# A change to a kernel

A Trainium2 kernel in raw Bass. Each change is traced through the code before it is run; then its result is given, and at the end why.

## The inputs

From the reference program:

~~~python
kernel_name = 'mk_seq_postln_d1_jaxref_r8_b83ff8'
~~~

The reference program's inputs, by name, type and shape:

~~~text
L0_attn_x: float32 [16, 256, 128]
L0_attn_Wq: float32 [128, 128]
L0_attn_bq: float32 [128]
L0_attn_Wk: float32 [128, 128]
L0_attn_bk: float32 [128]
L0_attn_Wv: float32 [128, 128]
L0_attn_bv: float32 [128]
L0_attn_Wo: float32 [128, 128]
L0_attn_bo: float32 [128]
L0_attn_head_mask: float32 [16]
L0_ffn_Wfc_s: float32 [128, 512]
L0_ffn_bfc_s: float32 [512]
L0_ffn_Wproj_s: float32 [512, 128]
L0_ffn_bproj_s: float32 [128]
L0_ffn_Wr: float32 [128, 8]
L0_ffn_Wfc: float32 [8, 128, 512]
L0_ffn_bfc: float32 [8, 512]
L0_ffn_Wproj: float32 [8, 512, 128]
L0_ffn_bproj: float32 [8, 128]
~~~

## The kernel

This version passes the check below. Parts that the changes do not touch are left out, as marked.

~~~python
from contextlib import ExitStack
import concourse.bass as bass
from concourse import mybir
F32 = mybir.dt.float32
BF16 = mybir.dt.bfloat16
ACT = mybir.ActivationFunctionType
ALU = mybir.AluOpType
AX_X = mybir.AxisListType.X
P = 128
D = 128
HEADS = 16
DH = D // HEADS
BATCHES = 16
SEQ = 256
TOKENS = BATCHES * SEQ
TILES = SEQ // P
# ... lines 17 to 20 left out
SCORE_SCALE = float(DH) ** -0.5
ROW_MAX = 6 * DH
FIRST_LOOP, LOOPS = 2, 5
PASSED = [None]
class Batch:
    def __init__(self, u, c, back):
        self.half = u + (c - back) // 2
        self.par = (c - back) % 2
        self.n = self.half * 2 + self.par
        self.fixed = isinstance(u, int)
    def exists(self):
        return not self.fixed or 0 <= self.n < BATCHES
    def since(self, n):
        return not self.fixed or self.n >= n
def wait_first(eng, semaphore, value):
    eng.wait_ge(semaphore, value)
    if not isinstance(value, int):
        eng.sem_inc(PASSED[0], 1)
def run_steps(eng, step):
    for t in range(2 * FIRST_LOOP):
        step(t // 2, t % 2)
    with eng.Fori(FIRST_LOOP, FIRST_LOOP + LOOPS) as u:
        step(u, 0)
        step(u, 1)
    for t in range(2 * (FIRST_LOOP + LOOPS), BATCHES + 3):
        step(t // 2, t % 2)
def build_attention(nc, a):
    ctx = ExitStack()
    with ctx:
        def sb(name, shape, dt=F32):
            return ctx.enter_context(nc.sbuf_tensor(name, shape, dt))
        def ps(name, shape, dt=F32):
            return ctx.enter_context(nc.psum_tensor(name, shape, dt))
        def sem(name):
            return ctx.enter_context(nc.semaphore(name))
# ... lines 56 to 100 left out
        x1_all = a["x1_all"]
# ... lines 102 to 135 left out
        heads_turned = sem("heads_turned")
        heads_evacuated = sem("heads_evacuated")
        xb_made = sem("xb_made")
        y_ready = sem("y_ready")
# ... lines 140 to 146 stand in the diff
            for tile, name in ((wq, "wq_t"), (wk, "wk_t"), (bq, "bq"), (bk, "bk"), (wv, "wv_t"), (wo, "wo_t"),
                               (bv, "bv")):
                sp.dma_start(tile[:], a[name]).then_inc(weights_in, 16)
            sp.dma_start(mask_col[:], a["mask"].unsqueeze(1).to_broadcast([HEADS, DH])).then_inc(weights_in, 16)
            def load_xt(b):
                sp.dma_start(x_t[:, b.par], a["x_t"][:, bass.ds(b.n * SEQ, SEQ)]).then_inc(xt_in[b.par], 16)
            load_xt(Batch(0, 0, 0))
# ... lines 154 to 168 left out
            def load_stacks(b, half):
                heads = slice(half * HALF, (half + 1) * HALF)
# ... lines 171 to 174 left out
            def step(u, c):
                b = Batch(u, c, 2)
                if b.exists():
                    load_max(b, 1)
                b = Batch(u, c, -1)
# ... lines 180 to 183 left out
                b = Batch(u, c, 2)
                if b.exists():
                    if b.since(2):
                        sp.wait_ge(xb_made, b.n - 1)
                    sp.dma_start(x_in[:, b.par], a["x"][bass.ds(b.n * SEQ, SEQ), :].rearrange("(t p) d -> p t d", p=P))\
                      .then_inc(x_loaded[b.par], 16)
                b = Batch(u, c, 0)
# ... lines 191 to 210 left out
                b = Batch(u, c, 1)
                if b.exists():
                    load_max(b, 0)
                b = Batch(u, c, 0)
# ... lines 215 to 219 left out
        def _(pool):
# ... lines 221 to 227 left out
            nc.gpsimd.affine_select(out=ident[:], in_=ident[:], compare_op=ALU.not_equal, fill=1.0, base=0,
                                    pattern=[[-1, P]], channel_multiplier=1).then_inc(consts_made, 1)
            pool.wait_ge(consts_made, 6)
            nc.gpsimd.tensor_copy(ident16[:], ident[:]).then_inc(consts_made, 1)
            def split_max(b, half):
                heads = slice(half * HALF, (half + 1) * HALF)
                largest = row_max[:, heads].rearrange("p h t -> p (h t)")
                rest, parts = max_rest[:, half], max_parts[:, half]
# ... lines 236 to 239 left out
                nc.gpsimd.tensor_scalar(parts[:, 0], largest, 1.0, 1.0, ALU.mult, ALU.mult).then_inc(max_split, 1)
                pool.wait_ge(max_split, done + 1)
                nc.gpsimd.tensor_tensor(rest, largest, parts[:, 0], ALU.subtract).then_inc(max_split, 1)
                wait_first(pool, max_split, done + 2)
                nc.gpsimd.tensor_scalar(parts[:, 1], rest, 1.0, 1.0, ALU.mult, ALU.mult).then_inc(max_split, 1)
                pool.wait_ge(max_split, done + 3)
                nc.gpsimd.tensor_tensor(parts[:, 2], rest, parts[:, 1], ALU.subtract).then_inc(max_split, 1)
            def split_qk(b):
                parts = qk_parts[:, b.par]
# ... lines 249 to 251 left out
                nc.gpsimd.tensor_scalar(parts[:, :, 0], qk[:], 1.0, 1.0, ALU.mult, ALU.mult).then_inc(qk_split, 1)
                pool.wait_ge(qk_split, 4 * b.n + 1)
                nc.gpsimd.tensor_tensor(qk_rest[:], qk[:], parts[:, :, 0], ALU.subtract).then_inc(qk_split, 1)
                wait_first(pool, qk_split, 4 * b.n + 2)
                nc.gpsimd.tensor_scalar(parts[:, :, 1], qk_rest[:], 1.0, 1.0, ALU.mult, ALU.mult).then_inc(qk_split, 1)
                pool.wait_ge(qk_split, 4 * b.n + 3)
                nc.gpsimd.tensor_tensor(parts[:, :, 2], qk_rest[:], parts[:, :, 1], ALU.subtract).then_inc(qk_split, 1)
            def step(u, c):
                b = Batch(u, c, 2)
                if b.exists():
                    split_max(b, 1)
                b = Batch(u, c, 0)
                if b.exists():
                    split_qk(b)
                b = Batch(u, c, 3)
                if b.exists():
# ... lines 268 to 272 left out
                    nc.gpsimd.tensor_tensor(xb[:], x_in[:, b.par], out_bias[:].unsqueeze(1).to_broadcast([P, TILES, D]),
                                            ALU.add).then_inc(xb_made, 1)
                b = Batch(u, c, 1)
                if b.exists():
                    split_max(b, 0)
                b = Batch(u, c, 3)
                if b.exists():
                    wait_first(pool, stats_done, 4 * b.n + 4)
                    if b.since(1):
                        wait_first(pool, x1_made, 2 * b.n)
                    nc.gpsimd.tensor_scalar(var_eps[:], mean_var[:, :, 1], EPS, None, ALU.add).then_inc(scale_done, 1)
                    pool.wait_ge(scale_done, 4 * b.n + 1)
                    nc.gpsimd.tensor_tensor(rstd[:], var_eps[:], minus_half[:], ALU.pow).then_inc(scale_done, 1)
                    pool.wait_ge(scale_done, 4 * b.n + 2)
# ... lines 287 to 292 stand in the diff
            def exp_pair(b, p):
                act.wait_ge(shifted_ready, PAIRS * b.n + p + 1)
                if b.since(1) or p >= 4:
                    act.wait_ge(quad_done, 4 * b.n + p // 2 - 1)
                nc.scalar.activation(probs[:, p % 4], st_ps[:, p % 2], ACT.Exp, scale=SCORE_SCALE).then_inc(exp_done, 1)
            def evacuate_max(b, half):
# ... lines 299 to 302 left out
                nc.scalar.activation(max_t[:, half], misc16[0:rows, 0:P], ACT.Copy).then_inc(max_evacuated, 1)
            def step(u, c):
                b = Batch(u, c, 0)
# ... lines 306 to 312 left out
                now, last = Batch(u, c, 2), Batch(u, c, 3)
# ... lines 314 to 316 left out
                if last.exists():
# ... lines 318 to 320 left out
                    nc.scalar.activation(av[:], av_ps[:], ACT.Copy).then_inc(av_evacuated, 1)
                b = Batch(u, c, 1)
                if b.exists():
# ... lines 324 to 326 left out
                    for s in range(2):
                        to = v_aug[:, b.par, :, s * HALF:(s + 1) * HALF, 16 * s:16 * s + DH]
                        of = misc_ps[:, 0:SEQ].rearrange("p (t s h d) -> p t s h d", t=TILES, s=2, d=DH)[:, :, s]
                        nc.scalar.activation(to, of, ACT.Copy).then_inc(v_evacuated, 1)
# ... lines 331 to 333 left out
                if last.exists():
# ... lines 335 to 337 left out
                    nc.scalar.activation(heads_t[:], misc_ps[:, 0:SEQ], ACT.Copy).then_inc(heads_evacuated, 1)
# ... lines 339 to 348 left out
                if last.exists():
                    act.wait_ge(scale_done, 4 * last.n + 4)
                    for t in range(TILES):
                        tile = last.n * TILES + t
# ... lines 353 to 359 stand in the diff
        def _(dve):
            nc.vector.memset(k_stack[:].rearrange("p b h t -> p (b h t)").bitcast(F32), 0.0).then_inc(k_cleared, 1)
            nc.vector.memset(v_aug[:], 0.0).then_inc(bv_made, 1)
            dve.wait_ge(bv_made, 1)
# ... lines 364 to 366 left out
            nc.vector.tensor_tensor(bv_masked[:], bv[:].to_broadcast([D, P]), mask_col[:].to_broadcast([D, P]), ALU.mult)\
# ... lines 368 to 370 left out
            nc.vector.tensor_tensor(out_bias[:], misc_ps[:, 0:D], bo_row[:], ALU.add).then_inc(bias_made, 1)
# ... lines 372 to 377 left out
            def step(u, c):
                now, last = Batch(u, c, 1), Batch(u, c, 3)
                if now.exists():
                    maxima(now, range(5))
                if last.exists():
# ... lines 383 to 388 left out
                    nc.vector.tensor_tensor(sum_scale[:].rearrange("p (t h) -> p t h", t=TILES),
                                            sum_inv[:].rearrange("p (t h) -> p t h", t=TILES),
                                            mask_row[:].unsqueeze(1).to_broadcast([P, TILES, HEADS]), ALU.mult)\
                      .then_inc(normalised, 1)
                    dve.wait_ge(normalised, 3 * last.n + 2)
                    nc.vector.tensor_tensor(heads_out[:].rearrange("p t (h d) -> p (t h) d", d=DH), blocks[:, :, 0:DH],
                                            sum_scale[:].unsqueeze(2).to_broadcast([P, 2 * HEADS, DH]), ALU.mult)\
# ... lines 396 to 398 left out
                if last.exists():
                    dve.wait_ge(y_ready, last.n + 1)
                    if last.since(1):
                        dve.wait_ge(scale_done, 4 * last.n)
                        dve.wait_ge(x1_made, 2 * last.n)
                    dve.wait_ge(xb_made, last.n + 1)
                    nc.vector.tensor_tensor(z[:], misc_ps[:, 0:SEQ].rearrange("p (t d) -> p t d", d=D), xb[:], ALU.add)\
                      .then_inc(z_made, 1)
                    dve.wait_ge(z_made, last.n + 1)
                    for t in range(TILES):
                        nc.vector.bn_stats(stats[:, t], z[:, t]).then_inc(stats_done, 1)
                    wait_first(dve, stats_done, 4 * last.n + 2)
                    for t in range(TILES):
# ... lines 412 to 420 stand in the diff
            pe.wait_ge(bv_made, 4)
            pe.wait_ge(weights_in, 128)
            nc.tensor.matmul(misc_ps[:, 0:D], bv_masked[:], wo[:], start=True, stop=True).then_inc(bias_ps, 1)
# ... lines 424 to 461 left out
            def step(u, c):
                new, now, late, last = (Batch(u, c, back) for back in range(4))
# ... lines 464 to 536 left out
F16 = mybir.dt.float16
I32 = mybir.dt.int32
U32 = mybir.dt.uint32
EXPERTS = 8
SHARED = EXPERTS
ALL = EXPERTS + 1
HIDDEN = 512
CHUNKS = HIDDEN // P
FC, PROJ = 0, HIDDEN
BOTH = HIDDEN + CHUNKS * D
TOP = 2
TOKEN_TILES = TOKENS // P
GROUP = 4
GROUPS = TOKEN_TILES // GROUP
EARLY_PLACED = 1
EMPTY_TILES = 12
BLOCK = 2 * P
SLOT_BLOCKS = TOP * TOKENS // BLOCK + EXPERTS - 1
SLOT_TILES = 2 * SLOT_BLOCKS
ROW = D + 2
ROW16 = 2 * ROW
TABLE_LEN = -(-(SLOT_BLOCKS + 4) // 4) * 4
GATE, DEST = D, D + 1
NOWHERE = 1 << 20
X_UNIT = 64.0
W_UNIT = 2048.0
UNIT = X_UNIT * W_UNIT
FAR_BELOW = -3.0e38
class Tile:
    def __init__(self, u, c, back, count):
# ... lines 567 to 569 left out
        self.fixed = isinstance(u, int)
    def exists(self):
        return not self.fixed or 0 <= self.n < self.count
    def since(self, n):
        return not self.fixed or self.n >= n
# ... lines 575 to 582 left out
def make_moe_buffers(nc, a, ctx):
    def sb(name, shape, dt=F32):
        return ctx.enter_context(nc.sbuf_tensor(name, shape, dt))
    a["x1_all"] = sb("x1_all", [P, TOKEN_TILES, D])
# ... lines 587 to 599 stand in the diff
    def weights(e):
        sp.dma_start(a["w32"][:, e, FC:FC + HIDDEN], a["w_fc"][:, e]).then_inc(a["moe_weights_in"], 16)
        sp.dma_start(a["w32"][:, e, PROJ:BOTH], a["w_proj"][:, e]).then_inc(a["moe_weights_in"], 16)
    def empty(lo, tiles):
        sp.dma_start(a["slots"][lo].rearrange("(s p) r -> p s r", p=P),
                     a["empty_row"][:].unsqueeze(1).to_broadcast([P, tiles, ROW])).then_inc(a["slots_emptied"], 16)
    after = FIRST_LOOP + LOOPS
    if not isinstance(u, int):
        if c == 0:
            weights(bass.ds(u - FIRST_LOOP, 1))
        else:
            empty(bass.ds((u - FIRST_LOOP) * (EMPTY_TILES * P), EMPTY_TILES * P), EMPTY_TILES)
    elif u >= after:
        step = 2 * (u - after) + c
        if LOOPS + step < ALL:
            weights(slice(LOOPS + step, LOOPS + step + 1))
        lo = (LOOPS + step) * EMPTY_TILES
        if lo < SLOT_TILES:
            hi = min(SLOT_TILES, lo + EMPTY_TILES)
# ... lines 619 to 637 stand in the diff
    pool.wait_ge(a["empty_made"], 1)
    nc.gpsimd.iota(empty[:].bitcast(I32)[:, DEST:DEST + 1], pattern=[[0, 1]], base=NOWHERE, channel_multiplier=0)\
      .then_inc(a["empty_made"], 1)
# ... lines 641 to 655 stand in the diff
    route_tokens(nc, a, dict(x1_all=x1_all, rows1=rows1, rows2=rows2, w32=w32, w16=w16, b32=b32, b16=b16, pick=pick, x16=x16,
                             ident_h=ident_h, slot_at=slot_at, expert_of=expert_of, b_units=b_units))
    shared_expert(nc, a, x1_all, rows1, rows2, w32, w16, b16, pick, x16, slot_at)
    routed_experts(nc, a, w16, b16, pick, ident_h, expert_of, b_units)
    add_and_normalise(nc, a, x1_all)
def place_rows(nc, a, rows1, rows2, slot_at, tiles):
    for t in tiles:
        for k, rows in enumerate((rows1, rows2)):
            nc.gpsimd.indirect_dma_start(out=a["slots"][:, :], out_offset=bass.IndirectOffsetOnAxis(
                ap=slot_at[:, k, t:t + 1], axis=0), in_=rows[:, t], in_offset=None).then_inc(a["rows_placed"], 16)
def shared_fc_bias(nc, h_ps, b16, pick):
    nc.tensor.matmul(h_ps, b16[:, ALL], pick[:], start=True, stop=False)
def fc_matmuls(nc, h_ps, w16, e, x_hi, x_lo, width, onto_bias):
    for c in range(CHUNKS):
# ... lines 670 to 673 left out
        mm = nc.tensor.matmul(to, one_of(w16[:, 1], e, lo, hi), x_hi, start=False,
                              stop=(c == CHUNKS - 1 or not onto_bias))
    return mm
def proj_matmuls(nc, y_ps, w16, b16, pick, e, h_hi, h_lo, width):
    nc.tensor.matmul(y_ps, pick[:, 0, 0:P], one_of(b16, e, 0, D), start=True, stop=False)
    for c in range(CHUNKS):
        lo, hi = PROJ + c * D, PROJ + (c + 1) * D
        units = slice(c * width, c * width + P)
        nc.tensor.matmul(y_ps, h_hi[:, units], one_of(w16[:, 0], e, lo, hi), start=False, stop=False)
        nc.tensor.matmul(y_ps, h_hi[:, units], one_of(w16[:, 1], e, lo, hi), start=False, stop=False)
        mm = nc.tensor.matmul(y_ps, h_lo[:, units], one_of(w16[:, 0], e, lo, hi), start=False, stop=(c == CHUNKS - 1))
    return mm
def one_of(weights, e, lo, hi):
    if isinstance(e, int):
        return weights[:, e, lo:hi]
    return weights[:, bass.ds(e, 1), lo:hi].rearrange("p o c -> p (o c)")
def route_tokens(nc, a, t):
# ... lines 691 to 696 stand in the diff
        def sb(name, shape, dt=F32):
            return ctx.enter_context(nc.sbuf_tensor(name, shape, dt))
        def ps(name, shape, dt=F32):
            return ctx.enter_context(nc.psum_tensor(name, shape, dt))
        def sem(name):
            return ctx.enter_context(nc.semaphore(name))
        TE = [P, TOKEN_TILES, EXPERTS]
# ... lines 704 to 716 stand in the diff
        equal = sb("equal", TE)
        score = sb("score", TE)
        first = sb("first", [P, TOKEN_TILES])
        hot = sb("hot", [P, TOP] + TE[1:])
        chosen = sb("chosen", TE, BF16)
        gap = sb("gap", [P, TOKEN_TILES])
        exp_gap = sb("exp_gap", [P, TOKEN_TILES])
        exp_sum = sb("exp_sum", [P, TOKEN_TILES])
        gate1 = sb("gate1", [P, TOKEN_TILES])
        in_tile = sb("in_tile", ET)
        up_to = sb("up_to", ET)
        filled = sb("filled", ET)
        blocks_of = sb("blocks_of", [P, EXPERTS])
        blocks_up_to = sb("blocks_up_to", [P, EXPERTS])
        block_base = sb("block_base", [P, EXPERTS])
        base = sb("base", ET)
        base2 = sb("base2", ET)
        place = sb("place", TE)
        at_expert = sb("at_expert", TE)
        slot_f = sb("slot_f", [P, TOP, TOKEN_TILES])
        passed_block = sb("passed_block", [1, TABLE_LEN, EXPERTS])
        expert_f = sb("expert_f", [1, TABLE_LEN])
        expert_capped = sb("expert_capped", [1, TABLE_LEN])
        turn_ps = ps("turn_ps", [P, 4, GROUP * P])
        turn16 = turn_ps[:].bitcast(F16)
        logit_ps = ps("logit_ps", [P, 512])
        before_ps = ps("before_ps", [P, 512])
        total_ps = ps("total_ps", [P, 512])
        router_in = sem("router_in")
# ... lines 746 to 754 stand in the diff
        gap_made = sem("gap_made")
        gap_exp = sem("gap_exp")
        chosen_made = sem("chosen_made")
        counts_ready = sem("counts_ready")
        slots_known = sem("slots_known")
        weights_high = sem("weights_high")
        weights_low = sem("weights_low")
        block = ctx.enter_context(nc.Block())
        @block.sync
# ... lines 764 to 805 stand in the diff
                if n:
                    pool.wait_ge(weights_low, 2 * n)
                nc.gpsimd.tensor_scalar(whole, whole, W_UNIT, 1.0, ALU.mult, ALU.mult).then_inc(weights_low, 1)
                pool.wait_ge(weights_low, 2 * n + 1)
                nc.gpsimd.tensor_tensor(low, whole, cut, ALU.subtract).then_inc(weights_low, 1)
            pool.wait_ge(weights_low, 4)
            pool.wait_ge(a["slots_emptied"], 16 * -(-SLOT_TILES // EMPTY_TILES))
            pool.wait_ge(rows_copied, 16)
            pool.wait_ge(slots_known, 1)
            place_rows(nc, a, rows1, rows2, slot_at, range(EARLY_PLACED))
        @block.scalar
# ... lines 817 to 826 stand in the diff
            nc.scalar.activation(b16[:], b32[:], ACT.Copy, scale=W_UNIT).then_inc(weights_high, 1)
            act.wait_ge(gap_made, 1)
            nc.scalar.activation(exp_gap[:], gap[:], ACT.Exp, scale=1.0 / UNIT).then_inc(gap_exp, 1)
            for e in range(0, EXPERTS, 2):
# ... lines 831 to 840 stand in the diff
                    for part in range(2):
                        mm = nc.tensor.transpose(turn16[:, g % 4, (2 * k + part) * P:(2 * k + part + 1) * P],
                                                 parts1[:, g * GROUP + k, part * D:(part + 1) * D], ident_h[:])
                mm.then_inc(turned, 1)
            def router(g):
                pe.wait_ge(x_turned[g % 2], g // 2 + 1)
                pe.wait_ge(router_split, 2)
                for k in range(GROUP):
                    n = g * GROUP + k
                    to = logit_ps[:, n * EXPERTS:(n + 1) * EXPERTS]
                    nc.tensor.matmul(to, x16[:, n, 0], wr16[:, 0], start=True, stop=False)
                    nc.tensor.matmul(to, x16[:, n, 0], wr16[:, 1], start=False, stop=False)
                    mm = nc.tensor.matmul(to, x16[:, n, 1], wr16[:, 0], start=False, stop=True)
                mm.then_inc(logits_ready, 1)
            for g in range(GROUPS + 2):
                if g < GROUPS:
                    turn(g)
# ... lines 858 to 864 stand in the diff
        @block.vector
        def _(dve):
            done = [0]
            def then(instruction):
                instruction.then_inc(routed, 1)
                done[0] += 1
                dve.wait_ge(routed, done[0])
# ... lines 872 to 884 stand in the diff
                    then(nc.vector.scalar_tensor_tensor(out=logits2[:], in0=hot[:, 0], scalar=FAR_BELOW, in1=logits[:],
                                                        op0=ALU.mult, op1=ALU.add))
                then(nc.vector.tensor_reduce(best[:, k], of[:], AX_X, ALU.max))
                if k == 1:
                    then(nc.vector.tensor_tensor(gap[:], best[:, 1], best[:, 0], ALU.subtract))
                    dve.sem_inc(gap_made, 1)
                then(nc.vector.tensor_tensor(equal[:], of[:], best[:, k].unsqueeze(2).to_broadcast(TE), ALU.is_equal))
                then(nc.vector.tensor_tensor(score[:], equal[:], from_end[:].unsqueeze(1).to_broadcast(TE), ALU.mult))
                then(nc.vector.tensor_reduce(first[:], score[:], AX_X, ALU.max))
                then(nc.vector.tensor_tensor(hot[:, k], score[:], first[:].unsqueeze(2).to_broadcast(TE), ALU.is_equal))
            then(nc.vector.tensor_tensor(chosen[:], hot[:, 0], hot[:, 1], ALU.add))
            dve.sem_inc(chosen_made, 1)
            dve.wait_ge(gap_exp, 1)
            then(nc.vector.tensor_scalar(exp_sum[:], exp_gap[:], UNIT, UNIT, ALU.mult, ALU.add))
            then(nc.vector.reciprocal(gate1[:], exp_sum[:]))
            then(nc.vector.tensor_tensor(rows2[:, :, GATE:GATE + 1], gate1[:].unsqueeze(2), exp_gap[:].unsqueeze(2), ALU.mult))
            then(nc.vector.tensor_copy(rows1[:, :, GATE:GATE + 1], gate1[:].unsqueeze(2)))
            dve.wait_ge(counts_ready, 2)
            then(nc.vector.tensor_copy(in_tile[:], total_ps[:, 0:TOKEN_TILES * EXPERTS].rearrange("p (t e) -> p e t", e=EXPERTS)))
            then(nc.vector.tensor_tensor_scan(up_to[:].rearrange("p e t -> p (e t)"), not_first[:].rearrange("p e t -> p (e t)"),
                                              in_tile[:].rearrange("p e t -> p (e t)"), 0.0, ALU.mult, ALU.add))
            then(nc.vector.tensor_tensor(filled[:], up_to[:, :, TOKEN_TILES - 1:TOKEN_TILES].to_broadcast(ET),
                                         block_start[:].unsqueeze(1).to_broadcast(ET), ALU.is_gt))
            then(nc.vector.tensor_reduce(blocks_of[:], filled[:], AX_X, ALU.add))
            then(nc.vector.tensor_tensor_scan(blocks_up_to[:], not_first[:, 0, 1:EXPERTS + 1], blocks_of[:], 0.0, ALU.mult, ALU.add))
            then(nc.vector.tensor_tensor(block_base[:], blocks_up_to[:], blocks_of[:], ALU.subtract))
            then(nc.vector.tensor_tensor(base[:], up_to[:], in_tile[:], ALU.subtract))
            then(nc.vector.scalar_tensor_tensor(out=base2[:], in0=block_base[:].unsqueeze(2).to_broadcast(ET), scalar=float(BLOCK),
                                                in1=base[:], op0=ALU.mult, op1=ALU.add))
            then(nc.vector.tensor_tensor(place[:], before_ps[:, 0:TOKEN_TILES * EXPERTS].rearrange("p (t e) -> p t e", e=EXPERTS),
                                         base2[:].rearrange("p e t -> p t e"), ALU.add))
            for k in range(TOP):
                then(nc.vector.tensor_tensor(at_expert[:], place[:], hot[:, k], ALU.mult))
                then(nc.vector.tensor_reduce(slot_f[:, k], at_expert[:], AX_X, ALU.add))
            then(nc.vector.tensor_copy(slot_at[:], slot_f[:]))
            dve.sem_inc(slots_known, 1)
            TABLE = [1, TABLE_LEN, EXPERTS]
            then(nc.vector.tensor_tensor(passed_block[:], number[0:1].unsqueeze(2).to_broadcast(TABLE),
                                         blocks_up_to[0:1].unsqueeze(1).to_broadcast(TABLE), ALU.is_ge))
            then(nc.vector.tensor_reduce(expert_f[:], passed_block[:], AX_X, ALU.add))
            then(nc.vector.tensor_scalar(expert_capped[:], expert_f[:], float(EXPERTS - 1), None, ALU.min))
            then(nc.vector.tensor_copy(expert_of[:], expert_capped[:]))
def shared_expert(nc, a, x1_all, rows1, rows2, w32, w16, b16, pick, x16, slot_at):
    ctx = ExitStack()
    with ctx:
        def sb(name, shape, dt=F32):
            return ctx.enter_context(nc.sbuf_tensor(name, shape, dt))
        def ps(name, shape, dt=F32):
            return ctx.enter_context(nc.psum_tensor(name, shape, dt))
        def sem(name):
            return ctx.enter_context(nc.semaphore(name))
        LAG = 2
        STEPS = TOKEN_TILES + LAG
        COLS = EXPERTS * BOTH // TOKEN_TILES
        hid = sb("hid", [P, 4, HIDDEN])
        hid16 = sb("hid16", [P, 4, 2, HIDDEN], F16)
# ... lines 941 to 945 left out
        block = ctx.enter_context(nc.Block())
        def at(u, c, back=0):
            return Tile(u, c, back, TOKEN_TILES)
        @block.gpsimd
        def _(pool):
            place_rows(nc, a, rows1, rows2, slot_at, range(EARLY_PLACED, TOKEN_TILES))
            pool.wait_ge(a["rows_placed"], 16 * TOP * TOKEN_TILES)
        @block.tensor
        def _(pe):
            def step(u, c):
                t = at(u, c)
                if t.exists():
                    if t.since(4):
                        pe.wait_ge(activated, t.n - 3)
                    if t.fixed:
                        x_hi, x_lo = x16[:, t.n, 0], x16[:, t.n, 1]
                    else:
                        x_hi, x_lo = (x16[:, bass.ds(t.n, 1), part].rearrange("p o n -> p (o n)") for part in range(2))
                    shared_fc_bias(nc, h_ps[:, t.buf], b16, pick)
                    fc_matmuls(nc, h_ps[:, t.buf], w16, SHARED, x_hi, x_lo, P, True).then_inc(hidden_ready, 1)
                t = at(u, c, LAG)
                if t.exists():
# ... lines 968 to 970 left out
                    proj_matmuls(nc, y_ps[:, t.buf, 0:D], w16, b16, pick, SHARED, hid16[:, t.buf, 0], hid16[:, t.buf, 1], P)\
                      .then_inc(projected, 1)
            run_tiles(pe, step, STEPS, TOKEN_TILES // 4)
        @block.scalar
        def _(act):
            def step(u, c):
                t = at(u, c)
                if t.exists():
# ... lines 979 to 981 left out
                    nc.scalar.activation(hid[:, t.buf], h_ps[:, t.buf], ACT.Gelu_apprx_tanh, scale=1.0 / UNIT).then_inc(activated, 1)
# ... lines 983 to 985 left out
                    nc.scalar.activation(hid16[:, t.buf, 0], hid[:, t.buf], ACT.Copy, scale=X_UNIT).then_inc(hidden_high, 1)
            run_tiles(act, step, TOKEN_TILES, TOKEN_TILES // 4)
        @block.vector
        def _(dve):
            w32_flat = w32.rearrange("p e c -> p (e c)")
            w_hi, w_lo = (w16[:, part].rearrange("p e c -> p (e c)") for part in range(2))
            def step(u, c):
                t = at(u, c)
                if t.exists():
                    cols = slice(t.n * COLS, (t.n + 1) * COLS) if t.fixed else bass.ds(t.n * COLS, COLS)
                    nc.vector.scalar_tensor_tensor(out=w_lo[:, cols], in0=w32_flat[:, cols], scalar=W_UNIT, in1=w_hi[:, cols],
                                                   op0=ALU.mult, op1=ALU.subtract).then_inc(expert_low, 1)
# ... lines 998 to 1000 left out
                    nc.vector.scalar_tensor_tensor(out=hid16[:, t.buf, 1], in0=hid[:, t.buf], scalar=X_UNIT,
                                                   in1=hid16[:, t.buf, 0], op0=ALU.mult, op1=ALU.subtract).then_inc(hidden_low, 1)
                t = at(u, c, LAG)
                if t.exists():
                    rows = slice(t.n, t.n + 1) if t.fixed else bass.ds(t.n, 1)
                    dve.wait_ge(projected, t.n + 1)
                    nc.vector.scalar_tensor_tensor(out=x1_all[:, rows], in0=y_ps[:, t.buf:t.buf + 1, 0:D], scalar=1.0 / UNIT,
                                                   in1=x1_all[:, rows], op0=ALU.mult, op1=ALU.add).then_inc(added, 1)
            run_tiles(dve, step, STEPS, TOKEN_TILES // 4)
def routed_experts(nc, a, w16, b16, pick, ident_h, expert_of, b_units):
    ctx = ExitStack()
    with ctx:
        def sb(name, shape, dt=F32):
            return ctx.enter_context(nc.sbuf_tensor(name, shape, dt))
        def ps(name, shape, dt=F32):
            return ctx.enter_context(nc.psum_tensor(name, shape, dt))
        def sem(name):
            return ctx.enter_context(nc.semaphore(name))
# ... lines 1019 to 1024 left out
        WIDE = CHUNKS * BLOCK
        rows_in = a["w32_or_slots"][:, 0:SLOT_TILES * ROW].rearrange("p (s r) -> p s r", r=ROW)
        parts_in = a["w32_or_slots"][:].bitcast(F16)[:, 0:SLOT_TILES * ROW16].rearrange("p (s r) -> p s r", r=ROW16)
        rows16 = sb("rows16", [D, 4, 2, BLOCK], F16)
        dest = sb("dest", [P, 4, 2], U32)
        bias = sb("bias", [P, 4, CHUNKS])
        hid = sb("hid_r", [P, 2, WIDE])
        hid16 = sb("hid16_r", [P, 4, 2, WIDE], F16)
        gated = sb("gated", [P, 4, 2, D])
        t_ps = ps("t_ps", [P, 2, 512])
        t16 = t_ps[:].bitcast(F16)
# ... lines 1036 to 1038 left out
        turned, rows_turned, dest_made = sem("row_turned"), sem("rows_turned"), sem("dest_made")
# ... lines 1040 to 1043 left out
        block = ctx.enter_context(nc.Block())
# ... lines 1045 to 1048 left out
        def load_experts(u, engine):
            start = isinstance(u, int) and u == 0
            lo = 0 if start else 4 * u - 4
            of = slice(lo, lo + 8) if isinstance(u, int) else bass.ds(lo, 8)
            _, values = nc.values_load_multi_w_load_instructions(
                expert_of[0:1, of], engines=[engine], min_val=0, max_val=EXPERTS - 1,
                skip_runtime_bounds_check_because="the table is capped at the last expert")
            return {k - (0 if start else 4): value for k, value in enumerate(values)}
# ... lines 1057 to 1066 left out
        def _(pool):
            def step(u, c):
                t = at(u, c)
                if t.exists():
                    wait_first(pool, gated_made, t.n + 1)
                    wait_first(pool, dest_made, t.n + 1)
                    for half in range(2):
                        nc.gpsimd.indirect_dma_start(out=a["results"][:, :], out_offset=bass.IndirectOffsetOnAxis(
                            ap=dest[:, t.buf, half:half + 1], axis=0), in_=gated[:, t.buf, half], in_offset=None,
                            bounds_check=TOP * TOKENS - 1, oob_is_err=False).then_inc(sent[t.buf], 16)
# ... lines 1077 to 1080 left out
        def _(pe):
            table = {}
            def step(u, c):
                t = at(u, c)
                if t.exists():
                    if t.fixed and t.n == 1:
# ... lines 1087 to 1089 left out
                    for half in range(2):
                        tile = 2 * t.n + half
                        for part in range(2):
                            of = parts_in[:, tile if t.fixed else bass.ds(tile, 1), part * D:(part + 1) * D]
# ... lines 1094 to 1097 left out
                    mm.then_inc(turned, 1)
                t = at(u, c, FC_LAG)
                if t.exists():
# ... lines 1101 to 1103 left out
                    fc_matmuls(nc, h_ps[:, t.buf % 2], w16, table[c - FC_LAG], rows16[:, t.buf, 0],
                               rows16[:, t.buf, 1], BLOCK, False).then_inc(hidden_ready, 1)
# ... lines 1106 to 1130 left out
        def _(act):
            def step(u, c):
                t = at(u, c, FC_LAG)
                if t.exists():
# ... lines 1135 to 1138 left out
                    for k in range(CHUNKS):
                        cols = slice(k * BLOCK, (k + 1) * BLOCK)
                        act_ = nc.scalar.activation(hid[:, t.buf % 2, cols], h_ps[:, t.buf % 2, cols], ACT.Gelu_apprx_tanh,
                                                    scale=1.0 / UNIT, bias=bias[:, t.buf, k:k + 1])
# ... lines 1143 to 1145 left out
        def _(dve):
            table = {}
            def step(u, c):
                t = at(u, c)
                if t.exists():
                    if t.since(4):
                        dve.wait_ge(activated, t.n - 3)
                    nc.vector.tensor_copy(bias[:, t.buf:t.buf + 1], b_units[:, bass.ds(table[c], 1)]).then_inc(bias_made, 1)
                    dve.wait_ge(turned, t.n + 1)
# ... lines 1155 to 1159 left out
                if t.exists():
                    tiles = slice(2 * t.n, 2 * t.n + 2) if t.fixed else bass.ds(2 * t.n, 2)
# ... lines 1162 to 1170 left out
                if t.exists():
# ... lines 1172 to 1177 left out
                    nc.vector.scalar_tensor_tensor(out=hid16[:, t.buf, 1], in0=hid[:, t.buf % 2], scalar=X_UNIT,
                                                   in1=hid16[:, t.buf, 0], op0=ALU.mult, op1=ALU.subtract).then_inc(hidden_low, 1)
# ... lines 1180 to 1193 left out
def add_and_normalise(nc, a, x1_all):
    ctx = ExitStack()
    with ctx:
        def sb(name, shape, dt=F32):
            return ctx.enter_context(nc.sbuf_tensor(name, shape, dt))
        def sem(name):
            return ctx.enter_context(nc.semaphore(name))
# ... lines 1201 to 1210 left out
        results_in = [sem(f"results_in{g}") for g in range(GROUPS)]
# ... lines 1212 to 1217 left out
        def _(sp):
# ... lines 1219 to 1223 left out
            for g in range(GROUPS):
                sp.wait_ge(normed, GROUP * (g + 1))
                sp.dma_start(a["out"][g * GROUP * P:(g + 1) * GROUP * P].rearrange("(t p) d -> p t d", p=P), first[:, g])\
                  .then_inc(out_written, 16)
            sp.wait_ge(out_written, 16 * GROUPS)
        @block.gpsimd
        def _(pool):
            nc.gpsimd.memset(minus_half2[:], -0.5).then_inc(half_made, 1)
            pool.wait_ge(half_made, 1)
            def sum_experts(g):
# ... lines 1234 to 1236 left out
                nc.gpsimd.tensor_tensor(both[:, g % DEEP], first[:, g], second[:, g], ALU.add).then_inc(both_made, 1)
            sum_experts(0)
            for g in range(GROUPS):
# ... lines 1240 to 1243 left out
                if g >= DEEP:
                    pool.wait_ge(normed, GROUP * (g - DEEP + 1))
# ... lines 1246 to 1248 left out
                nc.gpsimd.tensor_scalar(var_eps2[:], mean_var2[:, g % DEEP, :, 1], EPS, None, ALU.add).then_inc(scale2_done, 1)
# ... lines 1250 to 1252 left out
        def _(dve):
# ... lines 1254 to 1258 left out
            for g in range(GROUPS):
                dve.wait_ge(both_made, g + 1)
                if g >= DEEP:
                    dve.wait_ge(normed, GROUP * (g - DEEP + 1))
# ... lines 1263 to 1267 left out
                dve.wait_ge(totals, DVE_STEPS * g + 1 + GROUP)
# ... lines 1269 to 1280 left out
def build_program(nc, a):
    with ExitStack() as ctx:
        PASSED[0] = ctx.enter_context(nc.semaphore("passed"))
# ... lines 1284 to 1333 left out
~~~

## The check

Each version is built for the chip and then run in the instruction-level simulator with its race detector on. The run must end, and the outputs must be finite and agree with the reference within bounds. A version can fail by a data race, a semaphore race, a deadlock, NaN or inf, wrong values, a read of memory that it has not written, or a refusal by the build. The simulator fills memory that was never written with NaN and refuses most reads of bytes that still belong to an earlier tile.

## Change 1, to the kernel above

~~~diff
--- before.py
+++ after.py
@@ -140,7 +140,7 @@
         z_made = sem("z_made")
         stats_done = sem("stats_done")
         scale_done = sem("scale_done")
-        x1_made = a["x1_made"] = sem("x1_made")
+        x1_made = sem("x1_made")
         block = ctx.enter_context(nc.Block())
         @block.sync
         def _(sp):
@@ -287,6 +287,8 @@
                     nc.gpsimd.tensor_tensor(scaled_mean[:], mean_var[:, :, 0], rstd[:], ALU.mult).then_inc(scale_done, 1)
                     wait_first(pool, scale_done, 4 * b.n + 3)
                     nc.gpsimd.tensor_scalar(shift[:], scaled_mean[:], -1.0, 1.0, ALU.mult, ALU.mult).then_inc(scale_done, 1)
+                if isinstance(u, int) and 2 * u + c == 2 * (FIRST_LOOP + LOOPS):
+                    make_routing_constants(nc, pool, a)
             run_steps(pool, step)
         @block.scalar
         def _(act):
@@ -353,7 +355,6 @@
                         to = x1_all[:, tile] if last.fixed else x1_all[:, bass.ds(tile, 1)].rearrange("p o d -> p (o d)")
                         nc.scalar.activation(to, z[:, t], ACT.Identity,
                                              scale=rstd[:, t:t + 1], bias=shift[:, t:t + 1]).then_inc(x1_made, 1)
-                    make_high_parts(nc, act, a, last)
             act.wait_ge(weights_in, 128)
             run_steps(act, step)
         @block.vector
@@ -412,9 +413,6 @@
                         nc.vector.bn_aggr(mean_var[:, t], stats[:, t]).then_inc(stats_done, 1)
                 if now.exists():
                     maxima(now, range(13, HEADS))
-                b = Batch(u, c, 4)
-                if b.exists():
-                    make_low_parts(nc, dve, a, b)
             run_steps(dve, step)
         @block.tensor
         def _(pe):
@@ -587,13 +585,23 @@
     a["w32_or_slots"] = sb("w32_or_slots", [P, max(ALL * BOTH, SLOT_TILES * ROW)])
     a["w32"] = a["w32_or_slots"][:, 0:ALL * BOTH].rearrange("p (e c) -> p e c", c=BOTH)
     a["rows1"] = sb("rows1", [P, TOKEN_TILES, ROW])
+    a["rows2"] = sb("rows2", [P, TOKEN_TILES, ROW])
+    a["b32"] = sb("b32", [P, ALL + 1, P])
+    a["pick"] = sb("pick", [P, CHUNKS, P], F16)
+    a["ident_h"] = sb("ident_h", [P, P], F16)
+    a["before"] = sb("before", [P, P], BF16)
+    a["ones16"] = sb("ones16", [P, P], BF16)
+    a["counting"] = sb("counting", [P, TABLE_LEN], I32)
+    a["number"] = sb("number", [P, TABLE_LEN])
+    a["from_end"] = sb("from_end", [P, EXPERTS])
+    a["block_start"] = sb("block_start", [P, TOKEN_TILES])
+    a["not_first"] = sb("not_first", [P, EXPERTS, TOKEN_TILES])
+    a["routing_consts"] = ctx.enter_context(nc.semaphore("routing_consts"))
     a["empty_row"] = sb("empty_row", [P, ROW])
     a["slots"] = nc.dram_tensor("slots", [SLOT_TILES * P, ROW], F32, kind="Internal").ap()
     a["results"] = nc.dram_tensor("results", [TOP * TOKENS, D], F32, kind="Internal").ap()
     a["moe_weights_in"] = ctx.enter_context(nc.semaphore("moe_weights_in"))
     a["empty_made"] = ctx.enter_context(nc.semaphore("empty_made"))
-    a["x_high"] = ctx.enter_context(nc.semaphore("x_high"))
-    a["x_low"] = ctx.enter_context(nc.semaphore("x_low"))
     a["rows_placed"] = ctx.enter_context(nc.semaphore("rows_placed"))
     a["slots_emptied"] = ctx.enter_context(nc.semaphore("slots_emptied"))
 def load_for_moe(sp, a, u, c):
@@ -619,19 +627,38 @@
             empty(slice(lo * P, hi * P), hi - lo)
     elif 2 * u + c == 3:
         sp.wait_ge(a["empty_made"], 2)
-def make_high_parts(nc, act, a, b):
-    act.wait_ge(a["x1_made"], 2 * b.n + 2)
-    tiles = tiles_of(b)
-    nc.scalar.activation(a["rows1"][:].bitcast(F16)[:, tiles, 0:D], a["x1_all"][:, tiles], ACT.Copy, scale=X_UNIT)\
-      .then_inc(a["x_high"], 1)
-def make_low_parts(nc, dve, a, b):
-    dve.wait_ge(a["x_high"], b.n + 1)
-    tiles = tiles_of(b)
-    parts = a["rows1"][:].bitcast(F16)
-    nc.vector.scalar_tensor_tensor(out=parts[:, tiles, D:2 * D], in0=a["x1_all"][:, tiles], scalar=X_UNIT,
-                                   in1=parts[:, tiles, 0:D], op0=ALU.mult, op1=ALU.subtract).then_inc(a["x_low"], 1)
-def tiles_of(b):
-    return slice(b.n * TILES, (b.n + 1) * TILES) if b.fixed else bass.ds(b.n * TILES, TILES)
+def make_routing_constants(nc, pool, a):
+    ident_h, b32, before, ones16, pick, not_first, counting, number, from_end, block_start, rows1, rows2 = (
+        a[k] for k in ("ident_h", "b32", "before", "ones16", "pick", "not_first", "counting", "number", "from_end",
+                       "block_start", "rows1", "rows2"))
+    routing_consts = a["routing_consts"]
+    nc.gpsimd.memset(ident_h[:], 0.0).then_inc(routing_consts, 1)
+    nc.gpsimd.memset(b32[:], 0.0).then_inc(routing_consts, 1)
+    pool.wait_ge(routing_consts, 2)
+    nc.gpsimd.affine_select(out=ident_h[:], in_=ident_h[:], compare_op=ALU.not_equal, fill=1.0, base=0,
+                            pattern=[[-1, P]], channel_multiplier=1).then_inc(routing_consts, 1)
+    nc.gpsimd.memset(before[:], 1.0).then_inc(routing_consts, 1)
+    nc.gpsimd.memset(ones16[:], 1.0).then_inc(routing_consts, 1)
+    nc.gpsimd.memset(pick[:], 0.0).then_inc(routing_consts, 1)
+    nc.gpsimd.memset(not_first[:], 1.0).then_inc(routing_consts, 1)
+    nc.gpsimd.iota(counting[:], pattern=[[1, TABLE_LEN]], base=0, channel_multiplier=0).then_inc(routing_consts, 1)
+    nc.gpsimd.iota(rows1[:].bitcast(I32)[:, :, DEST:DEST + 1], pattern=[[P, TOKEN_TILES], [0, 1]], base=0,
+                   channel_multiplier=1).then_inc(routing_consts, 1)
+    nc.gpsimd.iota(rows2[:].bitcast(I32)[:, :, DEST:DEST + 1], pattern=[[P, TOKEN_TILES], [0, 1]], base=TOKENS,
+                   channel_multiplier=1).then_inc(routing_consts, 1)
+    pool.wait_ge(routing_consts, 10)
+    nc.gpsimd.affine_select(out=before[:], in_=before[:], compare_op=ALU.is_gt, fill=0.0, base=0,
+                            pattern=[[1, P]], channel_multiplier=-1).then_inc(routing_consts, 1)
+    nc.gpsimd.memset(not_first[:, :, 0:1], 0.0).then_inc(routing_consts, 1)
+    nc.gpsimd.tensor_copy(number[:], counting[:]).then_inc(routing_consts, 1)
+    for n, row in enumerate((0, 32)):
+        nc.gpsimd.affine_select(out=pick[:], in_=pick[:], compare_op=ALU.not_equal, fill=X_UNIT, base=-row,
+                                pattern=[[-1, CHUNKS], [0, P]], channel_multiplier=1).then_inc(routing_consts, 1)
+        pool.wait_ge(routing_consts, 14 + n)
+    nc.gpsimd.tensor_scalar(from_end[:], number[:, 0:EXPERTS], -1.0, float(EXPERTS), ALU.mult, ALU.add)\
+      .then_inc(routing_consts, 1)
+    nc.gpsimd.tensor_scalar(block_start[:], number[:, 0:TOKEN_TILES], float(BLOCK), 0.0, ALU.mult, ALU.add)\
+      .then_inc(routing_consts, 1)
 def make_empty_row(nc, pool, a):
     empty = a["empty_row"]
     nc.gpsimd.memset(empty[:], 0.0).then_inc(a["empty_made"], 1)
@@ -641,15 +668,10 @@
 def build_moe(nc, a, ctx):
     def sb(name, shape, dt=F32):
         return ctx.enter_context(nc.sbuf_tensor(name, shape, dt))
-    x1_all, w32 = a["x1_all"], a["w32"]
-    rows1 = a["rows1"]
-    rows2 = sb("rows2", [P, TOKEN_TILES, ROW])
+    x1_all, w32, rows1, rows2, b32, pick, ident_h = (a[k] for k in ("x1_all", "w32", "rows1", "rows2", "b32", "pick", "ident_h"))
     w16 = sb("w16", [P, 2, ALL, BOTH], F16)
-    b32 = sb("b32", [P, ALL + 1, P])
     b16 = sb("b16", [P, ALL + 1, P], F16)
-    pick = sb("pick", [P, CHUNKS, P], F16)
     x16 = sb("x16", [D, TOKEN_TILES, 2, P], F16)
-    ident_h = sb("ident_h", [P, P], F16)
     b_units = sb("b_units", [P, ALL, CHUNKS])
     slot_at = sb("slot_at", [P, TOP, TOKEN_TILES], U32)
     expert_of = sb("expert_of", [1, TABLE_LEN], I32)
@@ -691,6 +713,8 @@
     x1_all, rows1, rows2, w32, w16, b32, b16, pick, x16, ident_h, slot_at, expert_of = (
         t[k] for k in ("x1_all", "rows1", "rows2", "w32", "w16", "b32", "b16", "pick", "x16", "ident_h", "slot_at",
                        "expert_of"))
+    before, ones16, number, from_end, block_start, not_first = (
+        a[k] for k in ("before", "ones16", "number", "from_end", "block_start", "not_first"))
     parts1 = rows1[:].bitcast(F16)
     ctx = ExitStack()
     with ctx:
@@ -704,13 +728,6 @@
         ET = [P, EXPERTS, TOKEN_TILES]
         w_r = sb("w_r", [D, EXPERTS])
         wr16 = sb("wr16", [D, 2, EXPERTS], F16)
-        before = sb("before", [P, P], BF16)
-        ones16 = sb("ones16", [P, P], BF16)
-        counting = sb("counting", [P, TABLE_LEN], I32)
-        number = sb("number", [P, TABLE_LEN])
-        from_end = sb("from_end", [P, EXPERTS])
-        block_start = sb("block_start", [P, TOKEN_TILES])
-        not_first = sb("not_first", ET)
         logits = sb("logits", TE)
         logits2 = sb("logits2", TE)
         best = sb("best", [P, TOP, TOKEN_TILES])
@@ -746,9 +763,9 @@
         rows_copied = sem("rows_copied")
         x_turned = [sem("x_turned_act"), sem("x_turned_dve")]
         biases_in = sem("biases_in")
-        cleared = sem("cleared")
-        routing_consts = sem("routing_consts")
         turned = sem("turned")
+        x_high = sem("x_high")
+        x_low = sem("x_low")
         router_split = sem("router_split")
         logits_ready = sem("logits_ready")
         routed = sem("routed")
@@ -764,42 +781,14 @@
         def _(sp):
             sp.dma_start(w_r[:], a["w_r"]).then_inc(router_in, 16)
             sp.dma_start(t["b_units"][:], a["b_units"]).then_inc(biases_in, 16)
-            sp.wait_ge(cleared, 1)
             for row in (0, 32):
                 sp.dma_start(b32[row:row + CHUNKS, ALL], a["b_fc_shared"].rearrange("(c m) -> c m", m=P)).then_inc(biases_in, 16)
                 sp.dma_start(b32[row:row + 1, 0:ALL], a["b_proj"].unsqueeze(0)).then_inc(biases_in, 16)
-            sp.wait_ge(a["x_low"], BATCHES)
+            sp.wait_ge(x_low, GROUPS)
             sp.dma_start(rows2[:, :, 0:D], rows1[:, :, 0:D]).then_inc(rows_copied, 16)
             sp.wait_ge(rows_copied, 16)
         @block.gpsimd
         def _(pool):
-            nc.gpsimd.memset(ident_h[:], 0.0).then_inc(routing_consts, 1)
-            nc.gpsimd.memset(b32[:], 0.0).then_inc(cleared, 1)
-            pool.wait_ge(routing_consts, 1)
-            nc.gpsimd.affine_select(out=ident_h[:], in_=ident_h[:], compare_op=ALU.not_equal, fill=1.0, base=0,
-                                    pattern=[[-1, P]], channel_multiplier=1).then_inc(routing_consts, 1)
-            nc.gpsimd.memset(before[:], 1.0).then_inc(routing_consts, 1)
-            nc.gpsimd.memset(ones16[:], 1.0).then_inc(routing_consts, 1)
-            nc.gpsimd.memset(pick[:], 0.0).then_inc(routing_consts, 1)
-            nc.gpsimd.memset(not_first[:], 1.0).then_inc(routing_consts, 1)
-            nc.gpsimd.iota(counting[:], pattern=[[1, TABLE_LEN]], base=0, channel_multiplier=0).then_inc(routing_consts, 1)
-            nc.gpsimd.iota(rows1[:].bitcast(I32)[:, :, DEST:DEST + 1], pattern=[[P, TOKEN_TILES], [0, 1]], base=0,
-                           channel_multiplier=1).then_inc(routing_consts, 1)
-            nc.gpsimd.iota(rows2[:].bitcast(I32)[:, :, DEST:DEST + 1], pattern=[[P, TOKEN_TILES], [0, 1]], base=TOKENS,
-                           channel_multiplier=1).then_inc(routing_consts, 1)
-            pool.wait_ge(routing_consts, 9)
-            nc.gpsimd.affine_select(out=before[:], in_=before[:], compare_op=ALU.is_gt, fill=0.0, base=0,
-                                    pattern=[[1, P]], channel_multiplier=-1).then_inc(routing_consts, 1)
-            nc.gpsimd.memset(not_first[:, :, 0:1], 0.0).then_inc(routing_consts, 1)
-            nc.gpsimd.tensor_copy(number[:], counting[:]).then_inc(routing_consts, 1)
-            for n, row in enumerate((0, 32)):
-                nc.gpsimd.affine_select(out=pick[:], in_=pick[:], compare_op=ALU.not_equal, fill=X_UNIT, base=-row,
-                                        pattern=[[-1, CHUNKS], [0, P]], channel_multiplier=1).then_inc(routing_consts, 1)
-                pool.wait_ge(routing_consts, 13 + n)
-            nc.gpsimd.tensor_scalar(from_end[:], number[:, 0:EXPERTS], -1.0, float(EXPERTS), ALU.mult, ALU.add)\
-              .then_inc(routing_consts, 1)
-            nc.gpsimd.tensor_scalar(block_start[:], number[:, 0:TOKEN_TILES], float(BLOCK), 0.0, ALU.mult, ALU.add)\
-              .then_inc(routing_consts, 1)
             for n, (whole, cut, low) in enumerate(((w32[:, SHARED], w16[:, 0, SHARED], w16[:, 1, SHARED]),
                                                    (b32[32:64], b16[32:64], b16[32:64]))):
                 pool.wait_ge(weights_high, n + 1)
@@ -817,10 +806,19 @@
         def _(act):
             act.wait_ge(router_in, 16)
             nc.scalar.activation(wr16[:, 0], w_r[:], ACT.Copy, scale=W_UNIT).then_inc(router_split, 1)
-            for g in range(0, GROUPS, 2):
+            def cut(g):
+                tiles = slice(g * GROUP, (g + 1) * GROUP)
+                nc.scalar.activation(parts1[:, tiles, 0:D], x1_all[:, tiles], ACT.Copy, scale=X_UNIT).then_inc(x_high, 1)
+            def evacuate(g):
                 act.wait_ge(turned, g + 1)
                 nc.scalar.activation(x16[:, g * GROUP:(g + 1) * GROUP].rearrange("p t k n -> p (t k n)"), turn16[:, g % 4],
                                      ACT.Copy).then_inc(x_turned[0], 1)
+            for g in range(0, GROUPS + 2, 2):
+                for ahead in (g, g + 1):
+                    if ahead < GROUPS:
+                        cut(ahead)
+                if g >= 2:
+                    evacuate(g - 2)
             act.wait_ge(a["moe_weights_in"], 32 * ALL)
             act.wait_ge(biases_in, 80)
             nc.scalar.activation(w16[:, 0, SHARED], w32[:, SHARED], ACT.Copy, scale=W_UNIT).then_inc(weights_high, 1)
@@ -831,10 +829,9 @@
                 nc.scalar.activation(w16[:, 0, e:e + 2], w32[:, e:e + 2], ACT.Copy, scale=W_UNIT).then_inc(weights_high, 1)
         @block.tensor
         def _(pe):
-            pe.wait_ge(routing_consts, 2)
             def turn(g):
-                if g == GROUPS - 1:
-                    pe.wait_ge(a["x_low"], BATCHES)
+                pe.wait_ge(x_high, g + 1)
+                pe.wait_ge(x_low, g + 1)
                 if g >= 4:
                     pe.wait_ge(x_turned[g % 2], g // 2 - 1)
                 for k in range(GROUP):
@@ -858,7 +855,6 @@
                 if g >= 2:
                     router(g - 2)
             pe.wait_ge(chosen_made, 1)
-            pe.wait_ge(routing_consts, 10)
             used = chosen[:].rearrange("p t e -> p (t e)")
             nc.tensor.matmul(before_ps[:, 0:TOKEN_TILES * EXPERTS], before[:], used, start=True, stop=True).then_inc(counts_ready, 1)
             nc.tensor.matmul(total_ps[:, 0:TOKEN_TILES * EXPERTS], ones16[:], used, start=True, stop=True).then_inc(counts_ready, 1)
@@ -872,13 +868,20 @@
             dve.wait_ge(router_split, 1)
             nc.vector.scalar_tensor_tensor(out=wr16[:, 1], in0=w_r[:], scalar=W_UNIT, in1=wr16[:, 0], op0=ALU.mult,
                                            op1=ALU.subtract).then_inc(router_split, 1)
-            make_low_parts(nc, dve, a, Batch(0, BATCHES - 1, 0))
-            for g in range(1, GROUPS, 2):
-                dve.wait_ge(turned, g + 1)
-                nc.vector.tensor_copy(x16[:, g * GROUP:(g + 1) * GROUP].rearrange("p t k n -> p (t k n)"), turn16[:, g % 4])\
-                  .then_inc(x_turned[1], 1)
+            for g in range(0, GROUPS + 2, 2):
+                for ahead in (g, g + 1):
+                    if ahead < GROUPS:
+                        tiles = slice(ahead * GROUP, (ahead + 1) * GROUP)
+                        dve.wait_ge(x_high, ahead + 1)
+                        nc.vector.scalar_tensor_tensor(out=parts1[:, tiles, D:2 * D], in0=x1_all[:, tiles], scalar=X_UNIT,
+                                                       in1=parts1[:, tiles, 0:D], op0=ALU.mult, op1=ALU.subtract)\
+                          .then_inc(x_low, 1)
+                if g >= 2:
+                    tiles = slice((g - 1) * GROUP, g * GROUP)
+                    dve.wait_ge(turned, g)
+                    nc.vector.tensor_copy(x16[:, tiles].rearrange("p t k n -> p (t k n)"), turn16[:, (g - 1) % 4])\
+                      .then_inc(x_turned[1], 1)
             dve.wait_ge(logits_ready, GROUPS)
-            dve.wait_ge(routing_consts, 16)
             then(nc.vector.tensor_copy(logits[:], logit_ps[:, 0:TOKEN_TILES * EXPERTS].rearrange("p (t e) -> p t e", e=EXPERTS)))
             for k, of in enumerate((logits, logits2)):
                 if k == 1:
~~~

### Trace

1. Hunks in order.
 - `x1_made` is no longer stored in `a`.
 - Pool's attention `step` calls `make_routing_constants` when `2 * u + c == 14`.
 - ACT loses `make_high_parts`, and DVE loses `make_low_parts` with `Batch(u, c, 4)`.
 - `make_moe_buffers` gains rows2, b32, pick, ident_h, before, ones16, counting, number, from_end, block_start, not_first and semaphore `routing_consts`; it loses `x_high` and `x_low`.
 - The two part makers and `tiles_of` go; the constants function arrives.
 - `build_moe` and `route_tokens` take the buffers from `a`; `cleared` and the local `routing_consts` go; local `x_high` and `x_low` arrive.
 - SP waits `x_low` for GROUPS, with no `cleared` wait.
 - ACT gets `cut` and `evacuate`, DVE cuts low parts per group, PE's `turn` waits both, and three `routing_consts` waits go.

2. Does the constants call run exactly once? `run_steps` gives t = 0..3 with int u, the loop u = 2..6 with a register (`isinstance` false), then t = 14..18. At t = 14, u = 7 and c = 0, so 14 equals `2 * (2 + 5)`. No other t matches, so one call is emitted.

3. Are its counts right? The ident_h memset makes 1 and the b32 memset 2; `wait_ge(routing_consts, 2)` covers the ident_h clear. The affine_select makes 3, before 4, ones16 5, pick 6, not_first 7, counting 8, rows1 iota 9, rows2 iota 10. The wait for 10 stands ahead of every rewrite of before, not_first and pick and the read of counting. Then before makes 11, the not_first column 12, number 13, pick 14 with `14 + 0` waited, pick 15 with `14 + 1` waited. The number copy is inside the wait for 14, so from_end and block_start read finished data. All 17 increments are Pool's, and each wait equals all increments issued so far.

4. Can the constants collide in attention? Their writes go to own buffers and to column DEST = 129 of rows1 and rows2. The printed attention code now writes nothing into rows1: its two writers left with the part makers. The call follows Pool's shift instruction for batch 11; it waits only for Pool's own work, so it delays t = 15 without forming a cycle. Its operands are SBUF only, legal for GpSimd.

5. Which waits left with the attention parts? ACT's `wait_ge(a["x1_made"], 2 * b.n + 2)` and DVE's wait on `x_high`. Did either protect z, rstd or shift? DVE keeps `dve.wait_ge(x1_made, 2 * last.n)` before rewriting z, and Pool keeps `wait_first(pool, x1_made, 2 * b.n)` before the scale chain. Both stand in the unchanged lines, so the reuse of those buffers remains guarded.

6. What orders the previous block's writes against `cut`, which reads `x1_all` with no wait, and against the constants read by PE and DVE with the waits for 2, 10 and 16 removed? The last Pool constant, block_start, is followed by four more Pool steps but no completion wait for 16 or 17. At least ACT's last writes of `x1_all` hang on the boundary between two `nc.Block()` scopes.
 The printed code shows that this boundary carries data. In route_tokens, ACT's last loop writes `w16[:, 0, e:e + 2]` with an increment of `weights_high` and no wait after it. In shared_expert, DVE's first instruction reads `in1=w_hi[:, cols]` with no wait before it; that is w16 part 0, from another engine. The 32 trips of COLS = 256 cover all 8192 expert columns, the last pair included. A version with an unordered boundary would race there, while this one passes. The boundary therefore completes and orders the engines' work, which covers x1_all, ident_h, before, ones16, number, from_end, block_start and not_first.

7. Does removing `cleared` matter? SP's DMA writes into b32 rows 0..3, 32..35 and so on. The b32 memset is now in the attention block, so the same boundary orders it. `biases_in` still totals 16 for b_units plus 4 times 16, which is the 80 that ACT waits for.

8. Group pipeline by hand. ACT: cut 0, 1; cut 2, 3, evacuate 0; cut 4, 5, evacuate 2; cut 6, 7, evacuate 4; evacuate 6. DVE: low 0, 1; low 2, 3, copy 1 after turned 2; low 4, 5, copy 3 after turned 4; low 6, 7, copy 5 after turned 6; copy 7 after turned 8.
 PE: turn 0, turn 1, turn 2, router 0, turn 3, router 1, and so on. Could it lock? Router 0 needs evacuation 0, which needs turned 1; ACT has already issued cuts 2 and 3. Router 1 needs copy 1, after low 2 and 3, which need only x_high 4. Turn 4 needs cut 4 and low 4, which follow evacuate 0 and copy 1; these need turned 1 and 2. Turn 6 needs `x_turned[0]` at 2, evacuation 2, which needs turned 3. Turn 7 needs copy 3, which needs turned 4. The last, evacuate 6 and copy 7, need turned 7 and 8, and router 7 comes afterwards. No cycle appears.

9. Are the PSUM banks safe? `turn_ps` has four 2 KiB slots, one bank each. Turn 4 rewrites slot 0 after `x_turned[0] >= 1` (group 0); turn 5 waits for group 1, turn 6 for group 2, turn 7 for group 3. The Trainium skill's PSUM page says any two engines on one bank and quadrant collide; each slot passes from PE to its evacuator through `turned` and back through `x_turned`.

10. Are the rows1 bytes ordered? In fp16 columns, cut writes 0:128 and low writes 128:256 of each row; GATE and DEST lie beyond, at fp32 columns 128 and 129. DVE waits `x_high >= ahead + 1` before reading the high part. PE waits for both. SP's copy of 0:D waits `x_low >= 8`, and the eighth low part followed `x_high >= 8`. Each of these semaphores has one incrementing engine, so no alternative increment can meet a wait. Each group is 4 tiles, 8 groups make 32, so every tile is written before its turn, batch 15 included.

11. Space. The names moved earlier cost attention 16640 + 5120 + 1024 + 256 + 512 + 352 + 32 + 128 + 1024 = 25088 bytes per partition. With x1_all 16384, w32_or_slots 40560, rows1 16640 and empty_row 520, the outer total is 99192 of about 212992. Attention's own allocations are left out, so its total cannot be formed; nearly 114000 bytes remain for it. In the later phases only 2048 bytes are newly held, and routed_experts' printed buffers come to about 188440. No overflow is shown.

12. Names: `parts1` is set before `cut` uses it, `counting` is used only in the constants function, and no printed line still uses `tiles_of` or `a["x_high"]`. The arithmetic, scales and dtypes are the same as before, so values should stay the same.

13. Weighing: no printed line leads to a failure. The riskiest new access is ACT's unguarded read of x1_all in `cut`, with the unguarded constant reads beside it; the Block boundary closes it, as the unwaited `in1=w_hi[:, cols]` demonstrates. The unseen attention space total is the remaining doubt. The forecast is a pass.

Verdict before the run: it passes the check (chance of passing: 88 in 100).

### Result

The version passed the check.

## Why change 1 passed

A near version failed with a data race:

~~~text
RaceCondition: Single-core race (core 0)
READ(pick) without proper synchronization with prior op WRITE(pick) which is Pool instruction #256, but this READ is only synchronized with Pool instructions through #255.
Prior Instruction I-849 :  PL TensorScalarAffineSelect out=[dt.float16@pick_set:[[512, 128], [1, 512]]] in=[R[Pool_val_1115684864_850], dt.float16@pick_set:[[512, 128], [1, 512]]] base=0 pattern=[[-1, 4], [0, 128]] channel_multiplier=1 compare_op=AluOpType.not_equal fill_value=nan  update:S[routing_consts]++1
[cut]
~~~

From that version to this one:

~~~diff
--- before.py
+++ after.py
@@ -635,5 +635,5 @@
     nc.gpsimd.memset(ident_h[:], 0.0).then_inc(routing_consts, 1)
     nc.gpsimd.memset(b32[:], 0.0).then_inc(routing_consts, 1)
-    pool.wait_ge(routing_consts, 1)
+    pool.wait_ge(routing_consts, 2)
     nc.gpsimd.affine_select(out=ident_h[:], in_=ident_h[:], compare_op=ALU.not_equal, fill=1.0, base=0,
                             pattern=[[-1, P]], channel_multiplier=1).then_inc(routing_consts, 1)
@@ -647,5 +647,5 @@
     nc.gpsimd.iota(rows2[:].bitcast(I32)[:, :, DEST:DEST + 1], pattern=[[P, TOKEN_TILES], [0, 1]], base=TOKENS,
                    channel_multiplier=1).then_inc(routing_consts, 1)
-    pool.wait_ge(routing_consts, 9)
+    pool.wait_ge(routing_consts, 10)
     nc.gpsimd.affine_select(out=before[:], in_=before[:], compare_op=ALU.is_gt, fill=0.0, base=0,
                             pattern=[[1, P]], channel_multiplier=-1).then_inc(routing_consts, 1)
@@ -655,5 +655,5 @@
         nc.gpsimd.affine_select(out=pick[:], in_=pick[:], compare_op=ALU.not_equal, fill=X_UNIT, base=-row,
                                 pattern=[[-1, CHUNKS], [0, P]], channel_multiplier=1).then_inc(routing_consts, 1)
-        pool.wait_ge(routing_consts, 13 + n)
+        pool.wait_ge(routing_consts, 14 + n)
     nc.gpsimd.tensor_scalar(from_end[:], number[:, 0:EXPERTS], -1.0, float(EXPERTS), ALU.mult, ALU.add)\
       .then_inc(routing_consts, 1)
~~~

The easiest place to break is the renumbering in `make_routing_constants`. The `b32` memset used to increment `cleared`; it now makes increment 2 of `routing_consts`, so every later count rises by one. The `number` copy is 13 and the two `pick` selects are 14 and 15. `pool.wait_ge(routing_consts, 14 + n)` therefore holds the second select, which reads and rewrites `pick`, until the first has finished.

The near version kept `13 + n`. Its wait for 13 is met by the `number` copy, while the first `pick` select is still open. The message agrees: the read of `pick` is synchronised through Pool #255, and the earlier write is #256, an affine select that increments `routing_consts`. The reading instruction is cut off; it is likely the second select.

The other two old counts would probably not be reported. A wait for 1 already covers the `ident_h` memset, and 9 misses only the `rows2` iota, whose bytes no later line of that function touches.

The rule behind the message: a Pool instruction that reads what an earlier Pool instruction wrote needs a wait that covers that write, or an explicit drain, between them. Whether the near version would harm a chip is not run.

The trace in hindsight. The forecast was right. Step 3 decided it: recounted, the 17 increments and the waits for 2, 10, 14 and 15 agree, and `14 + 0` is the line the near version lacked. The weighing in step 13 names ACT's unguarded read of `x1_all`, closed by the Block boundary, as riskiest; the near version's fault lay instead in the counts that step 3 had closed.

Step 6 rests on an inference from the passing kernel: ACT's unwaited writes of `w16[:, 0, e:e + 2]`, then DVE's `in1=w_hi[:, cols]`. The clean run supports it. Step 11 leaves attention's space open because its allocations are left out; the build settles that it fits. Its sums 25088, 99192 and 188440 recount correctly.

To carry over. When an instruction's increment is moved from one semaphore to another that already counts a sequence, recount every later wait on it, and check that each wait reaches the increment of the write that the next reader on the same Pool queue depends on.
